# A change to a kernel

A Trainium2 kernel in raw Bass. Each change is traced through the code before it is run; then its result is given, and at the end why.

## The inputs

From the reference program:

~~~python
kernel_name = 'mk_vit_tower_d2_tok_img768_r4_514183'
~~~

The reference program's inputs, by name, type and shape:

~~~text
x: float32 [16, 3, 96, 96]
L0_tok_W_proj: float32 [192, 768]
L0_tok_b_proj: float32 [192]
L0_attn_w_qkv: float32 [192, 576]
L0_attn_w_out: float32 [192, 192]
L0_attn_b_out: float32 [192]
L0_attn_ln_g: float32 [192]
L0_attn_ln_b: float32 [192]
L0_ffn_phi: float32 [192, 64, 1]
L0_ffn_scale: float32 [1]
L0_ffn_w1: float32 [64, 192, 768]
L0_ffn_b1: float32 [64, 768]
L0_ffn_w2: float32 [64, 768, 192]
L0_ffn_b2: float32 [64, 192]
L1_attn_in_proj_w: float32 [384, 192]
L1_attn_x_proj_w: float32 [44, 192]
L1_attn_dt_proj_w: float32 [192, 12]
L1_attn_dt_proj_b: float32 [192]
L1_attn_A_log: float32 [192, 16]
L1_attn_D_param: float32 [192]
L1_attn_out_proj_w: float32 [192, 384]
L1_attn_conv_x_w: float32 [192, 1, 4]
L1_attn_conv_z_w: float32 [192, 1, 4]
L1_ffn_ln_gamma: float32 [192]
L1_ffn_ln_beta: float32 [192]
L1_ffn_router_w: float32 [192, 8]
L1_ffn_w1: float32 [8, 192, 768]
L1_ffn_w2: float32 [8, 768, 192]
~~~

## The kernel

This version passes the check below. Parts that the changes do not touch are left out, as marked.

~~~python
import numpy as np
import concourse.bass as bass
from concourse import mybir
from contextlib import ExitStack
B, L, D = 16, 36, 192
T = B * L
PD = 768
H = D // 2
NH, HD = 12, 16
NE, FF = 64, 768
NS, DTR, TAPS = 16, 12, 4
NX, TOPK = 8, 2
LN_EPS = 1e-5
LOG1P_MAX = 0.125
LOG1P = (0.15590593948099316, -0.2454479896579373, 0.3331359025735257, -0.4999969678046037, 0.9999999925054689)
RSQRT_GUESS = float(0x5F3759DF)
PAIR = 2 * L
NT = T // PAIR
KP = PD // 128
QUAD = 4
NQ = NE // QUAD
RING = 4
ROUNDS = NQ // RING
NFT = 3
KF = FF // 128
HALF = B // 2
TH = HALF * L
CC = D // 64
XD = DTR + 2 * NS
NG = 4
TT = 5
TP = TT * 128
LAST = T - (TT - 1) * 128
C_ID, C_HEAD, C_VM, C_BM, C_IOTA = 0, 128, 134, 326, 328
C_W = 336
W_QKV, W_OUT, W_PHI, W_RT, W_PHIS = 0, 3 * D, 4 * D, 4 * D + NE, 4 * D + NE + NX
W_W = 4 * D + NE + NX
R_BP, R_LG, R_LB, R_FG, R_FB = range(5)
K_CX, K_CZ, K_D, K_DT, K_AL, K_SC = 0, 12, 24, 27, 30, 78
K_W = 79
S_IN, S_XP, S_DT, S_OUT = 0, 768, 1032, 1416
S_W = S_OUT + 2 * CC * D
def build_tower(nc, patches, w_patch, consts, half_w, rows, cols, b1t, b2n, scan_w, w1q, w2q, f1, f2, out):
    fp32 = mybir.dt.float32
    ALU = mybir.AluOpType
    ACT = mybir.ActivationFunctionType
    AX = mybir.AxisListType.X
    ds = bass.ds
    MULT, ADD, SUB, MAX = ALU.mult, ALU.add, ALU.subtract, ALU.max
    ctx = ExitStack()
    with ctx:
        def sb(name, shape, dt=fp32):
            return ctx.enter_context(nc.sbuf_tensor(name, shape, dt))
        def sem(name):
            return ctx.enter_context(nc.semaphore(name))
# ... lines 56 to 59 left out
        cst = sb("cst", [128, C_W])
        ident = cst[:, C_ID:C_ID + 128]
# ... lines 62 to 66 left out
        hA = sb("hA", [PAIR, NT, D])
        ones = sb("ones", [128, 128])
        phin = sb("phin", [128, 2, NE])
        bn = sb("bn", [128, NT, 6])
        mv = sb("mv", [128, NT, 2])
        rs = [sb(f"rs{k}", [128, 64]) for k in range(5)]
        mxs = sb("mxs", [128, 4, NH])
        ar = sb("ar", [128, 10264])
        pat = ring[3][:, 0:KP * T].rearrange("p (k t) -> p k t", k=KP)
        wpa = ring[3][:, KP * T:KP * (T + D)].rearrange("p (k d) -> p k d", k=KP)
        def view(first, end, pattern=None, rows_=128, **kw):
            v = ar[0:rows_, first:end]
            return v.rearrange(pattern, **kw) if pattern else v
        xn = view(0, 1536, "p (t d) -> p t d", rows_=PAIR, t=NT)
        ysn = view(0, 1536, "p (t d) -> p t d", t=NT)
        xT = view(1536, 2688, "p (k t) -> p k t", k=2)
        TQ = T + 28
# ... lines 84 to 89 left out
        vbd = [view(8152 + 384 * n, 8536 + 384 * n, "p (b d) -> p b d", b=2) for n in range(2)]
        osb = view(8920, 9112)
        oT = view(9112, 10264, "p (k t) -> p k t", k=2)
        XS = view(1536, 4608, "p (a c e b) -> p a c e b", a=NE // 2, c=3, e=2)
        Lc = view(4608, 5120, "p (t n) -> p t n", rows_=PAIR, t=NT)
        Ld = view(5120, 5696, "p (b m) -> p b m", rows_=NE, b=B)
        cbd = view(5696, 6720, "p (t b n) -> p t b n", rows_=PAIR, t=NT, b=2)
        dbd = view(6720, 7744, "p (t b n) -> p t b n", rows_=PAIR, t=NT, b=2)
        cT = view(9216, 9792, "p (t m) -> p t m", t=NT)
        XSq = [view(9792 + 192 * n, 9984 + 192 * n, "p (a c m) -> p a c m", a=2, c=3) for n in range(2)]
        hs = [view(7680 + 384 * n, 8064 + 384 * n) for n in range(2)]
        hb = view(8448, 8832, "p (t g b) -> p t g b", t=NFT, g=8)
        hg = view(8832, 9216, "p (t g b) -> p t g b", t=NFT, g=8)
        ysb = view(5696, 5696 + RING * D, "p (s d) -> p s d", s=RING)
# ... lines 104 to 109 left out
        def slot1(n, p=128):
            o1[0] += n
            return ring[1][0:p, o1[0] - n:o1[0]]
# ... lines 113 to 126 left out
        GW = NG * TH
# ... lines 128 to 139 left out
        ps = [ctx.enter_context(nc.psum_tensor(f"ps{k}", [128, 512], fp32)) for k in range(8)]
# ... lines 141 to 150 left out
        (dve_step, act_step, pool_step, embedded, xn_ready, x_turned, xT_ready) = map(sem, (
            "dve_step", "act_step", "pool_step", "embedded", "xn_ready", "x_turned", "xT_ready"))
# ... lines 153 to 172 left out
            "down_done", "expert_added"))
        ys_dram = nc.dram_tensor("ys_dram", (NE, B, D), fp32, kind="Internal").ap()
        NUNIT = (NS // NG) * CC
        PADS = 8
        COMB = (0, 1, 4, 5)
        SO = (0, 1, 2, 6, 7)
        block = ctx.enter_context(nc.Block())
        @block.sync
        def _(sp_):
            for k in range(3):
                sp_.dma_start(wpa[:, 2 * k:2 * k + 2, :], w_patch[:, 2 * k:2 * k + 2, :]).then_inc(patch_loaded[k], 16)
                sp_.dma_start(pat[:, 2 * k:2 * k + 2, :], patches[:, 2 * k:2 * k + 2, :]).then_inc(patch_loaded[k], 16)
            sp_.dma_start(row[:, :, :], rows).then_inc(row_loaded, 16)
# ... lines 186 to 189 left out
            def load_quad(s, quad):
                sp_.dma_start(ring[s][:, 0:W1N], w1q[quad, :, :]).then_inc(w1_loaded[s], 16)
                sp_.dma_start(ring[s][:, W1N:2 * W1N], w2q[quad, :, :]).then_inc(w2_loaded[s], 16)
            def store_ys(s, quad):
                sp_.wait_ge(ys_ready, quad + 1)
                for q in range(QUAD):
                    p0 = 32 * q + B * (q % 2)
                    sp_.dma_start(ys_dram[ds(QUAD * quad + q, 1), :, :].rearrange("a b d -> (a b) d"), ysb[p0:p0 + B, s, :]).then_inc(ys_stored[s], 16)
            def load_ys(n0, n1):
                for s in range(RING):
                    sp_.wait_ge(ys_stored[s], 16 * n1 // RING)
                for odd in range(2):
                    sp_.dma_start(ysn[64 * odd + n0:64 * odd + n1, :, :], ys_dram[n0:n1, odd:B:2, :]).then_inc(ys_moved, 16)
# ... lines 203 to 225 left out
            for t in range(NT):
                a, end = PAIR * t, PAIR * (t + 1)
                while a < end:
                    m = min(end, (a // 128 + 1) * 128) - a
                    sp_.dma_start(hB[a % 128:a % 128 + m, a // 128, :], hA[a - PAIR * t:a - PAIR * t + m, t, :]).then_inc(resid_moved, 16)
                    a += m
                    n += 1
# ... lines 233 to 242 left out
        NMOVE = 0
# ... lines 244 to 248 left out
        YMOVE = 4
        @block.gpsimd
        def _(gp):
            gp.memset(ones[:, :], 1.0).then_inc(padded, 1)
            gp.wait_ge(padded, 1)
            for first, end, value in ((1536, 3896, 1.0), (9112, 10264, 1.0), (5048, 5912, 0.0), (5912, 6776, 1.0), (7640, 8152, 1.0), (8152, 8920, 0.0)):
                gp.memset(ar[96:128, first:end], value).then_inc(padded, 1)
            gp.wait_ge(padded, PADS - 1)
            gp.memset(qT[0:H, :, T:TQ], 0.0).then_inc(padded, 1)
# ... lines 258 to 260 left out
            def pool_link(ins):
                nonlocal steps
                ins.then_inc(pool_step, 1)
                steps += 1
                gp.wait_ge(pool_step, steps)
            def add_attention(g):
                two = slice(2 * g, 2 * g + 2)
                gp.wait_ge(an_ready, g + 1)
                pool_link(nc.gpsimd.tensor_tensor(xn[:, two, :], xn[:, two, :], row[0:PAIR, R_LG:R_LG + 1, :].to_broadcast([PAIR, 2, D]), MULT))
                pool_link(nc.gpsimd.tensor_tensor(xn[:, two, :], xn[:, two, :], row[0:PAIR, R_LB:R_LB + 1, :].to_broadcast([PAIR, 2, D]), ADD))
                nc.gpsimd.tensor_tensor(hA[:, two, :], hA[:, two, :], xn[:, two, :], ADD).then_inc(h1_ready, 1)
            gp.wait_ge(qk_saved, 8)
            for t in range(NT):
                if t == 6:
                    add_attention(0)
                if t >= 1:
                    gp.wait_ge(scores_done, t)
                for g in range(2):
                    ins = nc.gpsimd.tensor_tensor(
                        kbd[0:H, g, :, :],
                        kT[:, g:g + 1, PAIR * t:PAIR * (t + 1)].to_broadcast([H, 6, PAIR]),
                        cst[0:H, C_HEAD:C_HEAD + 6].rearrange("p (h a) -> p h a", a=1).to_broadcast([H, 6, PAIR]), MULT)
                ins.then_inc(kbd_ready, 1)
            for g in range(1, NT // 2):
                add_attention(g)
            gp.wait_ge(lc_done, 1)
            gp.memset(XS[:, :, :, :, :], 0.0).then_inc(xs_zero, 1)
            gp.wait_ge(xs_ready, 4)
            gp.tensor_copy(XSq[0], XS[:, 0:2, :, :, :].rearrange("p a c e b -> p a c (e b)")).then_inc(xsq_ready, 1)
            gp.tensor_copy(XSq[1], XS[:, 2:4, :, :, :].rearrange("p a c e b -> p a c (e b)")).then_inc(xsq_ready, 1)
            with gp.Fori(0, (NQ - 2) // 2) as r:
                for s in range(2):
                    gp.wait_ge(h_done, 2 * r + s + 1)
                    gp.tensor_copy(XSq[s], XS[:, ds(4 * r + (4 + 2 * s), 2), :, :, :].rearrange("p a c e b -> p a c (e b)")).then_inc(xsq_ready, 1)
            gp.wait_ge(xsq_ready, NQ)
            gp.memset(ar[96:128, 1536:2688], 1.0).then_inc(xT_padded, 1)
            for n in range(2 * NS):
                if n in (0, 30):
# ... lines 299 to 324 left out
        def _(act):
            A = nc.scalar.activation
            act.dma_start(cst[:, :], consts).then_inc(cst_loaded, 16)
            def save_turned(n0, tiles):
                for t in tiles:
                    act.wait_ge(x_turned, n0 + t + 1)
                    A(xT[0:H, :, PAIR * t:PAIR * (t + 1)], ps[t][0:H, 0:2 * PAIR].rearrange("p (k t) -> p k t", k=2), ACT.Copy).then_inc(xT_ready, 1)
            def triple(t):
                if t >= 2:
                    act.wait_ge(v_done, t - 1)
                for k in range(2):
                    ins = A(xR[t % 2][0:H, k, :, :, :], xT[0:H, k, PAIR * t:PAIR * (t + 1)].rearrange("p (b a l) -> p b a l", b=2, a=1).to_broadcast([H, 2, 3, L]), ACT.Copy)
                ins.then_inc(xR_ready, 1)
            act.wait_ge(padded, PADS)
            for half in range(2):
                save_turned(0, range(4 * half, 4 * half + 4))
                for c in (0, 2):
                    n = 4 * half + c
                    act.wait_ge(qk_done, n + 1)
                    A((qT if c < 2 else kT)[0:H, c % 2, half * TH:(half + 1) * TH], ps[n][0:H, 0:TH], ACT.Copy).then_inc(qk_saved, 1)
            act.wait_ge(xT_ready, NT)
            triple(0)
            for i in range(NT + 2):
                if 1 <= i <= NT:
                    t = i - 1
                    act.wait_ge(p_turned, t + 1)
                    if t >= 1:
                        act.wait_ge(av_done, t)
                    A(pT[0:3 * L], ps[2][0:3 * L, :].rearrange("p (g t) -> p g t", g=4), ACT.Copy).then_inc(pT_ready, 1)
                if i + 1 < NT:
                    triple(i + 1)
                if i < NT:
                    act.wait_ge(shifted, i + 1)
                    A(prob[i % 2], prob[i % 2], ACT.Exp, scale=HD ** -0.5).then_inc(exp_done, 1)
                if 2 <= i < NT + 2:
                    t = i - 2
                    act.wait_ge(o_turned, t + 1)
                    A(oT[0:H, :, PAIR * t:PAIR * (t + 1)].rearrange("p k (b l) -> p k b l", b=2),
                      ps[5][0:H, 0:256].rearrange("p (k b l) -> p k b l", k=2, b=2)[:, :, :, 0:L], ACT.Copy).then_inc(oT_ready, 1)
            save_turned(NT, range(NT))
            act.wait_ge(sm_shift, 1)
            A(Ld, Ld, ACT.Exp).then_inc(sm_exp, 1)
            act.wait_ge(sm_shift, 2)
            A(Lc, Lc, ACT.Exp).then_inc(sm_exp, 1)
            act.wait_ge(xs_zero, 1)
            for n, (p0, p1, bank, c, e) in enumerate(((0, 128, 0, 0, 0), (0, 64, 1, 1, 0), (64, 128, 1, 1, 1), (0, 128, 2, 2, 1))):
                act.wait_ge(xs_done, 4)
                A(XS[p0:p1, :, c, e, :].rearrange("p a b -> p b a"), ps[bank][p0:p1, :].rearrange("p (b a) -> p b a", b=B), ACT.Copy).then_inc(xs_ready, 1)
            for n in range(2):
                act.wait_ge(c_turned, n + 1)
                A(cT[:, 4 * n:4 * n + 4, :], ps[6 + n][:, 0:4 * PAIR].rearrange("p (t m) -> p t m", t=4), ACT.Copy).then_inc(cT_ready, 1)
            with act.Fori(0, ROUNDS) as r:
                for s in range(RING):
                    act.wait_ge(h_done, RING * r + s + 1)
                    A(hs[s % 2], ps[s % 2][:, 0:NFT * 128], ACT.Copy).then_inc(h_saved, 1)
                    act.wait_ge(b1_added, RING * r + s + 1)
                    A(hg, hb, ACT.Gelu).then_inc(gelu_done, 1)
            save_turned(2 * NT, range(NT))
            A(negA, col[:, K_AL:K_AL + CC * NS], ACT.Exp).then_inc(act_step, 1)
            for c in range(CC):
                act.wait_ge(in_done, CC + c + 1)
                A(zr[:, c, :, :], ps[CC + c][:, 0:TH].rearrange("p (b l) -> p b l", b=HALF), ACT.Copy).then_inc(z_saved, 1)
            for c in range(CC):
                act.wait_ge(conv_ready, c + 1)
                A(u[:, c, :, :], u[:, c, :, :], ACT.Silu).then_inc(u_ready, 1)
            act.wait_ge(xd_done, 1)
            A(xd, ps[6][0:2 * XD, 0:TH], ACT.Copy).then_inc(xd_saved, 1)
            act.wait_ge(sp_t, 1)
            A(sp[1], sp[0], ACT.Abs).then_inc(sp_act, 1)
            act.wait_ge(sp_act, 1)
            A(sp[1], sp[1], ACT.Exp, scale=-1.0).then_inc(sp_act, 1)
            act.wait_ge(sp_act, 2)
            A(delta, sp[1], ACT.Ln, bias=1.0).then_inc(sp_act, 1)
            bc = [0]
            def save_bc(upto):
                while bc[0] < upto:
                    n = bc[0]
                    act.wait_ge(bc_done, n + 1)
                    A((Bb if n % 2 == 0 else Cb)[:, n // 2, :], ps[6 + n % 2][:, 0:TH], ACT.Copy).then_inc(bc_saved, 1)
                    bc[0] += 1
            act.wait_ge(dA_zeroed, 2)
# ... lines 406 to 421 left out
            for half in range(2):
                p0 = 64 * half
                A(ybd[p0:p0 + 64, CC:2 * CC, half * TH:(half + 1) * TH], zc[p0:p0 + 64, :, :, :].rearrange("p c b l -> p c (b l)"), ACT.Silu).then_inc(z_ready, 1)
            for t in range(TT):
                act.wait_ge(tk_turned, t + 1)
                A(tkT[0:H, :, 128 * t:128 * (t + 1)], ps[t][0:H, 0:256].rearrange("p (k t) -> p k t", k=2), ACT.Copy).then_inc(tkT_ready, 1)
            act.wait_ge(rt_shift, 1)
            A(rt[1], rt[0], ACT.Exp).then_inc(rt_exp, 1)
            with act.Fori(0, NX // 2) as r:
                for s in range(2):
# ... lines 432 to 436 left out
        def _(dve):
            V = nc.vector
            chain = [0]
            def link(ins):
                ins.then_inc(dve_step, 1)
                chain[0] += 1
                dve.wait_ge(dve_step, chain[0])
            def rsqrt(p, n, first=0):
                z, t, y = (rs[k][0:p, first:first + n] for k in (0, 4, 3))
                link(V.tensor_scalar(y.bitcast(mybir.dt.int32), z.bitcast(mybir.dt.int32), -0.5, RSQRT_GUESS, MULT, ADD))
                for _ in range(3):
                    link(V.tensor_tensor(t, y, y, MULT))
                    link(V.scalar_tensor_tensor(out=t, in0=t, scalar=-0.5, in1=z, op0=MULT, op1=MULT))
                    link(V.scalar_tensor_tensor(out=y, in0=t, scalar=1.5, in1=y, op0=ADD, op1=MULT))
            def statistics(x, p, t0, n):
                for t in range(n):
                    ins = V.bn_stats(bn[0:p, t0 + t, :], x[:, t, :])
                link(ins)
                for t in range(n):
                    ins = V.bn_aggr(mv[0:p, t0 + t, :], bn[0:p, t0 + t, :])
                link(ins)
            def deviations(x, p, t0, n):
                statistics(x, p, t0, n)
                link(V.tensor_scalar(rs[0][0:p, t0:t0 + n], mv[0:p, t0:t0 + n, 1], LN_EPS, None, ADD))
                rsqrt(p, n, t0)
            def deviations_twice(x, p, t0, n, first, scale, op, value):
                statistics(x, p, t0, n)
                var, z, r = mv[0:p, t0:t0 + n, 1], rs[0][0:p, first:first + n], rs[4][0:p, first:first + n]
                link(V.tensor_scalar(z, var, LN_EPS, None, ADD))
                link(V.reciprocal(r, z))
                link(V.scalar_tensor_tensor(out=r, in0=r, scalar=scale, in1=var, op0=MULT, op1=MULT))
                link(V.tensor_scalar(rs[0][0:p, first + n:first + 2 * n], r, value, None, op))
                rsqrt(p, 2 * n, first)
            def normalise(dst, x, p, t0, n, first=None):
                first = t0 if first is None else first
                for t in range(n):
                    yield V.tensor_scalar(dst[:, t, :], x[:, t, :], mv[0:p, t0 + t, 0:1], rs[3][0:p, first + t:first + t + 1], SUB, MULT)
            def norm_in_halves(produce):
                n = NT // 2
                for half in range(2):
                    four = slice(half * n, (half + 1) * n)
                    produce(half)
                    deviations(hA[:, four, :], PAIR, half * n, n)
                    for ins in normalise(xn[:, four, :], hA[:, four, :], PAIR, half * n, n):
                        ins.then_inc(xn_ready, 1)
            def rowof(k, p, n):
                return row[0:p, k:k + 1, :].to_broadcast([p, n, D])
            dve.wait_ge(row_loaded, 16)
            def embedding(half):
                for t in range(4 * half, 4 * half + 4):
                    dve.wait_ge(embedded, t + 1)
                    ins = V.tensor_tensor(hA[:, t, :], ps[t][0:PAIR, 0:D], row[0:PAIR, R_BP, :], ADD)
                link(ins)
            norm_in_halves(embedding)
            dve.wait_ge(hw_loaded, 16)
            phi = hw[:, :, W_PHI:W_PHI + NE]
            V.tensor_tensor(phin[:, :, :], phi, phi, MULT).then_inc(phi_sq, 1)
            dve.wait_ge(padded, PADS)
            for half in range(2):
                for c in (1, 3):
                    n = 4 * half + c
                    dve.wait_ge(qk_done, n + 1)
                    V.tensor_copy((qT if c < 2 else kT)[0:H, c % 2, half * TH:(half + 1) * TH], ps[n][0:H, 0:TH]).then_inc(qk_saved, 1)
            for i in range(NT + 4):
                if i < NT:
                    dve.wait_ge(v_done, i + 1)
                    if i >= 2:
                        dve.wait_ge(av_done, i - 1)
                    V.tensor_tensor(vbd[i % 2][0:3 * L], ps[3][0:3 * L, 0:2 * D].rearrange("p (b d) -> p b d", b=2),
                                    cst[0:3 * L, C_VM:C_VM + D].rearrange("p (a d) -> p a d", a=1).to_broadcast([3 * L, 2, D]), MULT).then_inc(vbd_ready, 1)
                    dve.wait_ge(scores_done, i + 1)
                    s3 = ps[i % 2][:, 0:NH * L].rearrange("p (h k) -> p h k", h=NH)
                    link(V.tensor_reduce(mxs[:, 0, :], s3, AX, MAX))
                    if i >= 2:
                        dve.wait_ge(p_turned, i - 1)
                    V.tensor_tensor(prob[i % 2], s3, mxs[:, 0, :].rearrange("p (h a) -> p h a", a=1).to_broadcast([128, NH, L]), SUB).then_inc(shifted, 1)
                if i == 1:
                    dve.wait_ge(phi_sum, 1)
# ... lines 515 to 517 left out
                    link(V.tensor_scalar(rs[3][:, 0:NE], rs[3][:, 0:NE], col[:, K_SC:K_SC + 1], None, MULT))
                    V.tensor_tensor(phin[:, :, :], phi, rs[3][:, 0:NE].rearrange("p (a n) -> p a n", a=1).to_broadcast([128, 2, NE]), MULT).then_inc(phi_ready, 1)
                g = (i - 4) // 2
                if 1 <= i <= NT:
# ... lines 522 to 525 left out
                    V.tensor_tensor(osb.rearrange("p (h d) -> p h d", h=NH), ps[4][:, 0:D].rearrange("p (h d) -> p h d", h=NH),
                                    mxs[:, 2 + t % 2, :].rearrange("p (h a) -> p h a", a=1).to_broadcast([128, NH, HD]), MULT).then_inc(o_ready, 1)
                if i >= 4 and i % 2 == 0:
                    dve.wait_ge(y_done, 2 * g + 2)
                    y2 = ps[6 + g % 2][0:PAIR, 0:2 * D].rearrange("p (t d) -> p t d", t=2)
                    deviations(y2, PAIR, 2 * g, 2)
                    for ins in normalise(xn[:, 2 * g:2 * g + 2, :], y2, PAIR, 2 * g, 2):
                        pass
                    ins.then_inc(an_ready, 1)
                if i < NT:
                    dve.wait_ge(exp_done, i + 1)
                    link(V.tensor_reduce(mxs[:, 1, :], prob[i % 2], AX, ADD))
                    link(V.reciprocal(mxs[:, 2 + i % 2, :], mxs[:, 1, :]))
                if i >= 5 and i % 2 == 1:
                    dve.wait_ge(h1_ready, g + 1)
                    h2t, first = hA[:, 2 * g:2 * g + 2, :], NT + 4 * g
                    deviations_twice(h2t, PAIR, 2 * g, 2, first, float(D), MAX, 1e-24)
                    both = rs[3][0:PAIR, first:first + 2]
                    link(V.tensor_tensor(both, rs[3][0:PAIR, first + 2:first + 4], both, MULT))
                    for ins in normalise(xn[:, 2 * g:2 * g + 2, :], h2t, PAIR, 2 * g, 2, first=first):
                        ins.then_inc(xn_ready, 1)
            dve.wait_ge(ld_done, 2)
            mxd, smd = rs[0][0:NE, 0:B], rs[1][0:NE, 0:B]
            for half in range(2):
                bs = slice(half * HALF, (half + 1) * HALF)
                l3 = ps[half][0:NE, 0:TH].rearrange("p (b m) -> p b m", b=HALF)
                link(V.tensor_reduce(mxd[:, bs], l3, AX, MAX))
                ins = V.tensor_tensor(Ld[:, bs, :], l3, mxd[:, bs].rearrange("p (b a) -> p b a", a=1).to_broadcast([NE, HALF, L]), SUB)
            ins.then_inc(sm_shift, 1)
            dve.wait_ge(lc_done, 1)
            mxc, smc = rs[2][0:PAIR, 0:NT], rs[3][0:PAIR, 0:NT]
            l3 = ps[2][0:PAIR, :].rearrange("p (t n) -> p t n", t=NT)
            link(V.tensor_reduce(mxc, l3, AX, MAX))
            V.tensor_tensor(Lc, l3, mxc.rearrange("p (t a) -> p t a", a=1).to_broadcast([PAIR, NT, NE]), SUB).then_inc(sm_shift, 1)
            dve.wait_ge(sm_exp, 1)
            link(V.tensor_reduce(smd, Ld, AX, ADD))
            link(V.reciprocal(smd, smd))
            V.tensor_tensor(Ld, Ld, smd.rearrange("p (b a) -> p b a", a=1).to_broadcast([NE, B, L]), MULT).then_inc(d_ready, 1)
            dve.wait_ge(d_turned, 1)
            for b in range(2):
                ins = V.tensor_scalar(dbd[:, :, b, :], ps[3][0:PAIR, :].rearrange("p (t n) -> p t n", t=NT), cst[0:PAIR, C_BM + b:C_BM + b + 1], None, MULT)
            ins.then_inc(dbd_ready, 1)
            dve.wait_ge(sm_exp, 2)
            link(V.tensor_reduce(smc, Lc, AX, ADD))
            link(V.reciprocal(smc, smc))
            link(V.tensor_tensor(Lc, Lc, smc.rearrange("p (t a) -> p t a", a=1).to_broadcast([PAIR, NT, NE]), MULT))
            for b in range(2):
                ins = V.tensor_scalar(cbd[:, :, b, :], Lc, cst[0:PAIR, C_BM + b:C_BM + b + 1], None, MULT)
            ins.then_inc(c_ready, 1)
            dve.wait_ge(bias_loaded, 32)
            dve.wait_ge(cT_ready, 2)
            def quad_steps(r):
                for s in range(RING):
                    dve.wait_ge(h_turned, RING * r + s + 1)
                    V.tensor_tensor(hb.rearrange("p t g b -> p (t g) b"), ps[2 + s % 2][:, 0:NFT * 128].rearrange("p (g b) -> p g b", b=B),
                                    b1[:, ds(RING * r + s, 1), :, :].rearrange("p a t g -> p (a t g)").rearrange("p (g a) -> p g a", a=1).to_broadcast([128, NFT * 8, B]), ADD).then_inc(b1_added, 1)
                    dve.wait_ge(ys_done, RING * r + s + 1)
                    if not (isinstance(r, int) and r == 0):
                        dve.wait_ge(ys_stored[s], 16 * QUAD * r)
                    V.tensor_copy(ysb[:, s, :], ps[4 + s % 2][:, 0:D]).then_inc(ys_ready, 1)
# ... lines 586 to 588 left out
            def combined(half):
                for k in range(2 * half, 2 * half + 2):
                    dve.wait_ge(comb_done, k + 1)
                    ins = V.tensor_tensor(hA[:, 2 * k:2 * k + 2, :], ps[COMB[k]][0:PAIR, 0:2 * D].rearrange("p (t d) -> p t d", t=2), hA[:, 2 * k:2 * k + 2, :], ADD)
                ins.then_inc(hA_ready, 1)
                dve.wait_ge(hA_ready, half + 1)
            norm_in_halves(combined)
            dve.wait_ge(act_step, 1)
            V.tensor_scalar(negA, negA, -1.0, None, MULT).then_inc(negA_ready, 1)
            for c in range(CC):
                dve.wait_ge(in_done, c + 1)
# ... lines 600 to 603 left out
                link(V.scalar_tensor_tensor(out=u[:, c, :, 0:L - 1], in0=src[:, :, 1:L], scalar=w[2], in1=u[:, c, :, 0:L - 1], op0=MULT, op1=ADD))
                V.scalar_tensor_tensor(out=u[:, c, :, 0:L - 2], in0=src[:, :, 2:L], scalar=w[3], in1=u[:, c, :, 0:L - 2], op0=MULT, op1=ADD).then_inc(conv_ready, 1)
            for c in range(CC):
                dve.wait_ge(dt_done, c + 1)
# ... lines 608 to 616 left out
            link(V.copy_predicated(delta, du.bitcast(mybir.dt.uint32), sp[2]))
            V.scalar_tensor_tensor(out=delta, in0=sp[0], scalar=0.0, in1=delta, op0=MAX, op1=ADD).then_inc(delta_ready, 1)
            dve.wait_ge(delta_ready, 1)
            dve.wait_ge(u_ready, CC)
            link(V.tensor_tensor(du, delta, u.rearrange("p c b l -> p c (b l)"), MULT))
            for k in range(NUNIT):
# ... lines 623 to 625 left out
                dve.wait_ge(dA_ready, k + 1)
                V.tensor_tensor_scan(hst[k % 2], dA[k % 2], dBu[k % 2], 0.0, MULT, ADD).then_inc(scan_done, 1)
                dve.wait_ge(scan_done, k + 1)
                if k >= 2:
# ... lines 630 to 653 left out
            link(V.tensor_tensor(tk, tk, rowof(R_FG, 128, TT), MULT))
            V.tensor_tensor(tk, tk, rowof(R_FB, 128, TT), ADD).then_inc(tk_ready, 1)
            dve.wait_ge(logit_done, 1)
            lg = ps[5][:, 0:TT * NX].rearrange("p (t e) -> p t e", t=TT)
            m5, s5 = mxs[:, 0, 0:TT], mxs[:, 1, 0:TT]
            def wide(x, n=NX):
                return x.rearrange("p (t a) -> p t a", a=1).to_broadcast([128, TT, n])
            link(V.tensor_reduce(m5, lg, AX, MAX))
            V.tensor_tensor(rt[0], lg, wide(m5), SUB).then_inc(rt_shift, 1)
            dve.wait_ge(rt_exp, 1)
            link(V.tensor_reduce(s5, rt[1], AX, ADD))
# ... lines 665 to 683 left out
            with dve.Fori(0, NX // 2) as r:
                for s in range(2):
                    for t in range(TT):
                        p = 128 if t < TT - 1 else LAST
                        dve.wait_ge(down_done, 2 * TT * r + (TT * s + t + 1))
                        V.scalar_tensor_tensor(out=hB[0:p, t, :], in0=ps[3 + t][0:p, 0:D], scalar=gates[0:p, t, ds(2 * r + s, 1)], in1=hB[0:p, t, :],
                                               op0=MULT, op1=ADD).then_inc(expert_added, 1)
        @block.tensor
        def _(pe):
            mm, tr = nc.tensor.matmul, nc.tensor.transpose
            for k in range(KP):
                if k % 2 == 0:
                    pe.wait_ge(patch_loaded[k // 2], 32)
                for t in range(NT):
                    ins = mm(ps[t][0:PAIR, 0:D], pat[:, k, PAIR * t:PAIR * (t + 1)], wpa[:, k, :], start=(k == 0), stop=(k == KP - 1))
                    if k == KP - 1:
                        ins.then_inc(embedded, 1)
            def turn_tokens(n0, tiles=range(NT)):
                for t in tiles:
                    pe.wait_ge(xn_ready, n0 + t + 1)
                    for k in range(2):
                        ins = tr(ps[t][0:H, k * PAIR:(k + 1) * PAIR], xn[:, t, k * H:(k + 1) * H], ident[0:PAIR, 0:PAIR])
                    ins.then_inc(x_turned, 1)
# ... lines 707 to 709 left out
            for half in range(2):
                turn_tokens(0, range(4 * half, 4 * half + 4))
                pe.wait_ge(xT_ready, 4 * half + 4)
                for c in range(4):
                    for k in range(2):
# ... lines 715 to 721 left out
            for i in range(NT + 3):
                if i >= 3:
# ... lines 724 to 727 left out
                    if t >= 4 and t % 2 == 0:
                        pe.wait_ge(an_ready, t // 2 - 1)
                    for k in range(2):
                        ins = mm(ps[6 + t // 2 % 2][0:PAIR, t % 2 * D:(t % 2 + 1) * D], oT[:, k, PAIR * t:PAIR * (t + 1)], hw[:, k, W_OUT:W_OUT + D], start=(k == 0), stop=(k == 1))
# ... lines 732 to 748 left out
                if i < NT:
# ... lines 750 to 752 left out
                    for b in range(2):
                        t0 = PAIR * i + L * b
                        for g in range(2):
                            ins = mm(ps[i % 2][64 * b:64 * b + 64, g * 6 * L:(g + 1) * 6 * L], qT[:, g, t0:t0 + 64], kbd[:, g, :, b * L:(b + 1) * L], start=True, stop=True)
                    ins.then_inc(scores_done, 1)
                if 1 <= i <= NT:
                    t = i - 1
# ... lines 760 to 769 left out
                    pe.wait_ge(o_ready, t + 1)
                    if t >= 1:
                        pe.wait_ge(oT_ready, t)
                    for k in range(2):
                        ins = tr(ps[5][0:H, k * 128:(k + 1) * 128], osb[:, k * H:(k + 1) * H], ident)
                    ins.then_inc(o_turned, 1)
            turn_tokens(NT)
            pe.wait_ge(xT_ready, 2 * NT)
            for half in range(2):
                for k in range(2):
                    ins = mm(ps[half][0:NE, 0:TH], phin[:, k, :], xT[:, k, half * TH:(half + 1) * TH], start=(k == 0), stop=(k == 1))
                ins.then_inc(ld_done, 1)
            for t in range(NT):
                for k in range(2):
                    ins = mm(ps[2][0:PAIR, t * NE:(t + 1) * NE], xT[:, k, PAIR * t:PAIR * (t + 1)], phin[:, k, :], start=(k == 0), stop=(k == 1))
            ins.then_inc(lc_done, 1)
            pe.wait_ge(d_ready, 1)
            for t in range(NT):
                ins = tr(ps[3][0:PAIR, t * NE:(t + 1) * NE], Ld[:, 2 * t:2 * t + 2, :].rearrange("p b m -> p (b m)"), ident[0:NE, 0:NE])
            ins.then_inc(d_turned, 1)
            pe.wait_ge(dbd_ready, 1)
            for bank, p0, m, d0, e in ((0, 0, 128, 0, 0), (1, 0, 64, 128, 0), (1, 64, 64, 0, 1), (2, 0, 128, 64, 1)):
                for t in range(NT):
                    ins = mm(ps[bank][p0:p0 + m, t * NE:(t + 1) * NE], xn[:, t, d0:d0 + m], dbd[:, t, :, e:NE:2], start=True, stop=True)
                ins.then_inc(xs_done, 1)
            pe.wait_ge(c_ready, 1)
            for t in range(NT):
                ins = tr(ps[6 + t // 4][:, (t % 4) * PAIR:(t % 4 + 1) * PAIR], cbd[:, t, :, :].rearrange("p b n -> p (b n)"), ident[0:PAIR, 0:PAIR])
                if t % 4 == 3:
                    ins.then_inc(c_turned, 1)
            pe.wait_ge(cT_ready, 2)
            with pe.Fori(0, ROUNDS) as r:
                for s in range(RING):
                    pe.wait_ge(w1_loaded[s], 16 * r + 16)
                    pe.wait_ge(xsq_ready, RING * r + s + 1)
                    for c in range(3):
                        for j in range(4):
                            a, fh = j // 2, j % 2
# ... lines 808 to 817 left out
                            for q in range(QUAD):
                                a = q // 2
                                g0 = 4 * a + 2 * fh
                                ins = mm(ps[4 + s % 2][32 * q:32 * q + 32, 0:D], hg[:, t, g0:g0 + 2, :].rearrange("p g b -> p (g b)"), w2s[s][:, q, fh * NFT + t, :],
                                         start=(fh == 0 and t == 0), stop=(fh == 1 and t == NFT - 1))
                    ins.then_inc(ys_done, 1)
            pe.wait_ge(ys_moved, 16 * YMOVE)
            for t in range(NT):
                dst = ps[COMB[t // 2]][0:PAIR, (t % 2) * D:(t % 2 + 1) * D]
                mm(dst, cT[:, t, :], b2[:, :], start=True, stop=False)
                ins = mm(dst, cT[:, t, :], ysn[:, t, :], start=False, stop=True)
                if t % 2:
                    ins.then_inc(comb_done, 1)
            turn_tokens(2 * NT)
            pe.wait_ge(xT_padded, 1)
            pe.wait_ge(xT_ready, 3 * NT)
            pe.wait_ge(scan_w_loaded, 16)
            for c in range(2 * CC):
# ... lines 836 to 844 left out
            for c in range(CC):
                mm(ps[c][:, 0:TH], w_dt[:, c, :], xd, start=True, stop=True).then_inc(dt_done, 1)
            def spread(n):
                if n == 0:
                    pe.wait_ge(sel_ready, 1)
                if n >= 2:
                    pe.wait_ge(bc_saved, n - 1)
                mm(ps[6 + n % 2][:, 0:TH], sel[n], xd, start=True, stop=True).then_inc(bc_done, 1)
            sent = 0
            for k in range(NUNIT + 1):
# ... lines 855 to 892 left out
            def up(s, rnd, e):
                pe.wait_ge(f1_loaded[s], 16 * rnd + 16)
                for n in range(12):
                    f, half = n // 2, n % 2
                    if not (isinstance(e, int) and e == 0 and n < 3):
                        pe.wait_ge(silu_done, 12 * e + (n - 2))
                    for k in range(2):
                        ins = mm(ps[n % 3][:, 0:TH], f1s[s][:, k, f * 128:(f + 1) * 128], tkT[:, k, half * TH:(half + 1) * TH], start=(k == 0), stop=(k == 1))
                    ins.then_inc(up_done, 1)
# ... lines 902 to 923 left out
def layouts(x, L0_tok_W_proj, L0_tok_b_proj, L0_attn_w_qkv, L0_attn_w_out, L0_attn_b_out, L0_attn_ln_g, L0_attn_ln_b,
# ... lines 925 to 928 left out
    C = np.ascontiguousarray
    def halves(w, row=None):
        out = np.zeros((128, 2, w.shape[1]), f4)
        out[0:H] = w.reshape(2, H, -1).transpose(1, 0, 2)
        if row is not None:
            out[H, 1] = row
        return out
# ... lines 936 to 946 left out
    def by_channel(w):
        w = w.reshape(CC, 64, -1).transpose(1, 0, 2).reshape(64, -1)
        return np.concatenate([w, w])
# ... lines 950 to 957 left out
    for half in range(2):
# ... lines 959 to 970 left out
def kernel(**inputs):
    import concourse.bacc as bacc
    from concourse.bass_utils import run_bass_kernel_spmd
    nc = bacc.Bacc("TRN2", target_bir_lowering=False, num_devices=1)
    arrays = layouts(**{k: np.asarray(v) for k, v in inputs.items()})
    names = {k: f"in_{k}_dram" for k in arrays}
    args = {k: nc.dram_tensor(names[k], a.shape, mybir.dt.from_np(a.dtype), kind="ExternalInput").ap() for k, a in arrays.items()}
    out = nc.dram_tensor("out_dram", (T, D), mybir.dt.float32, kind="ExternalOutput").ap()
    build_tower(nc, out=out, **args)
    r = run_bass_kernel_spmd(nc, [{names[k]: a for k, a in arrays.items()}], core_ids=[0])
    return r.results[0]["out_dram"].reshape(B, L, D)
~~~

## The check

Each version is built for the chip and then run in the instruction-level simulator with its race detector on. The run must end, and the outputs must be finite and agree with the reference within bounds. A version can fail by a data race, a semaphore race, a deadlock, NaN or inf, wrong values, a read of memory that it has not written, or a refusal by the build. The simulator fills memory that was never written with NaN and refuses most reads of bytes that still belong to an earlier tile.

## Change 1, to the kernel above

~~~diff
--- before.py
+++ after.py
@@ -93,8 +93,8 @@
         XS = view(1536, 4608, "p (a c e b) -> p a c e b", a=NE // 2, c=3, e=2)
         Lc = view(4608, 5120, "p (t n) -> p t n", rows_=PAIR, t=NT)
         Ld = view(5120, 5696, "p (b m) -> p b m", rows_=NE, b=B)
-        cbd = view(5696, 6720, "p (t b n) -> p t b n", rows_=PAIR, t=NT, b=2)
-        dbd = view(6720, 7744, "p (t b n) -> p t b n", rows_=PAIR, t=NT, b=2)
+        cbd = view(6464, 7488, "p (t b n) -> p t b n", rows_=PAIR, t=NT, b=2)
+        dbd = view(8192, 9216, "p (t b n) -> p t b n", rows_=PAIR, t=NT, b=2)
         cT = view(9216, 9792, "p (t m) -> p t m", t=NT)
         XSq = [view(9792 + 192 * n, 9984 + 192 * n, "p (a c m) -> p a c m", a=2, c=3) for n in range(2)]
         hs = [view(7680 + 384 * n, 8064 + 384 * n) for n in range(2)]
@@ -176,6 +176,11 @@
         PADS = 8
         COMB = (0, 1, 4, 5)
         SO = (0, 1, 2, 6, 7)
+        XS_PARTS = ((0, 0, 128, 0, 0), (1, 0, 64, 128, 0), (1, 64, 64, 0, 1), (2, 0, 128, 64, 1))
+        def slot_inputs(half, n):
+            c, p0, m, _, e = XS_PARTS[n]
+            bs = slice(half * HALF, (half + 1) * HALF)
+            return (XS[p0:p0 + m, :, c, e, bs].rearrange("p a b -> p b a"), ps[4 + c][p0:p0 + m, half * 4 * NE:(half + 1) * 4 * NE].rearrange("p (b a) -> p b a", b=HALF))
         block = ctx.enter_context(nc.Block())
         @block.sync
         def _(sp_):
@@ -281,11 +286,14 @@
                         kT[:, g:g + 1, PAIR * t:PAIR * (t + 1)].to_broadcast([H, 6, PAIR]),
                         cst[0:H, C_HEAD:C_HEAD + 6].rearrange("p (h a) -> p h a", a=1).to_broadcast([H, 6, PAIR]), MULT)
                 ins.then_inc(kbd_ready, 1)
-            for g in range(1, NT // 2):
+            for g in range(1, NT // 2 - 1):
                 add_attention(g)
-            gp.wait_ge(lc_done, 1)
-            gp.memset(XS[:, :, :, :, :], 0.0).then_inc(xs_zero, 1)
-            gp.wait_ge(xs_ready, 4)
+            gp.wait_ge(scores_done, NT)
+            gp.wait_ge(h1_ready, 3)
+            gp.memset(ar[:, 2688:4608], 0.0).then_inc(xs_zero, 1)
+            gp.wait_ge(lc_done, 2)
+            gp.memset(ar[:, 1536:2688], 0.0).then_inc(xs_zero, 1)
+            gp.wait_ge(xs_ready, 8)
             gp.tensor_copy(XSq[0], XS[:, 0:2, :, :, :].rearrange("p a c e b -> p a c (e b)")).then_inc(xsq_ready, 1)
             gp.tensor_copy(XSq[1], XS[:, 2:4, :, :, :].rearrange("p a c e b -> p a c (e b)")).then_inc(xsq_ready, 1)
             with gp.Fori(0, (NQ - 2) // 2) as r:
@@ -362,23 +370,30 @@
                     A(oT[0:H, :, PAIR * t:PAIR * (t + 1)].rearrange("p k (b l) -> p k b l", b=2),
                       ps[5][0:H, 0:256].rearrange("p (k b l) -> p k b l", k=2, b=2)[:, :, :, 0:L], ACT.Copy).then_inc(oT_ready, 1)
             save_turned(NT, range(NT))
-            act.wait_ge(sm_shift, 1)
-            A(Ld, Ld, ACT.Exp).then_inc(sm_exp, 1)
-            act.wait_ge(sm_shift, 2)
+            for half in range(2):
+                act.wait_ge(sm_shift, half + 1)
+                bs = slice(half * HALF, (half + 1) * HALF)
+                A(Ld[:, bs, :], Ld[:, bs, :], ACT.Exp).then_inc(sm_exp, 1)
+            act.wait_ge(xs_zero, 2)
+            for half in range(2):
+                for n in (0, 1):
+                    act.wait_ge(xs_done, 4 * half + n + 1)
+                    dst, src = slot_inputs(half, n)
+                    A(dst, src, ACT.Copy).then_inc(xs_ready, 1)
+            act.wait_ge(sm_shift, 3)
             A(Lc, Lc, ACT.Exp).then_inc(sm_exp, 1)
-            act.wait_ge(xs_zero, 1)
-            for n, (p0, p1, bank, c, e) in enumerate(((0, 128, 0, 0, 0), (0, 64, 1, 1, 0), (64, 128, 1, 1, 1), (0, 128, 2, 2, 1))):
-                act.wait_ge(xs_done, 4)
-                A(XS[p0:p1, :, c, e, :].rearrange("p a b -> p b a"), ps[bank][p0:p1, :].rearrange("p (b a) -> p b a", b=B), ACT.Copy).then_inc(xs_ready, 1)
-            for n in range(2):
-                act.wait_ge(c_turned, n + 1)
-                A(cT[:, 4 * n:4 * n + 4, :], ps[6 + n][:, 0:4 * PAIR].rearrange("p (t m) -> p t m", t=4), ACT.Copy).then_inc(cT_ready, 1)
-            with act.Fori(0, ROUNDS) as r:
+            def hidden(r):
                 for s in range(RING):
                     act.wait_ge(h_done, RING * r + s + 1)
                     A(hs[s % 2], ps[s % 2][:, 0:NFT * 128], ACT.Copy).then_inc(h_saved, 1)
                     act.wait_ge(b1_added, RING * r + s + 1)
                     A(hg, hb, ACT.Gelu).then_inc(gelu_done, 1)
+            hidden(0)
+            for n in range(2):
+                act.wait_ge(c_turned, n + 1)
+                A(cT[:, 4 * n:4 * n + 4, :], ps[6 + n][:, 0:4 * PAIR].rearrange("p (t m) -> p t m", t=4), ACT.Copy).then_inc(cT_ready, 1)
+            with act.Fori(1, ROUNDS) as r:
+                hidden(r)
             save_turned(2 * NT, range(NT))
             A(negA, col[:, K_AL:K_AL + CC * NS], ACT.Exp).then_inc(act_step, 1)
             for c in range(CC):
@@ -491,13 +506,21 @@
             dve.wait_ge(hw_loaded, 16)
             phi = hw[:, :, W_PHI:W_PHI + NE]
             V.tensor_tensor(phin[:, :, :], phi, phi, MULT).then_inc(phi_sq, 1)
+            def unit_rows(t0, n):
+                dve.wait_ge(h1_ready, min((t0 + n) // 2, 3))
+                first = NT + 2 * t0
+                deviations_twice(hA[:, t0:t0 + n, :], PAIR, t0, n, first, float(D), MAX, 1e-24)
+                both = rs[3][0:PAIR, first:first + n]
+                link(V.tensor_tensor(both, rs[3][0:PAIR, first + n:first + 2 * n], both, MULT))
+                for ins in normalise(xn[:, t0:t0 + n, :], hA[:, t0:t0 + n, :], PAIR, t0, n, first=first):
+                    ins.then_inc(xn_ready, 1)
             dve.wait_ge(padded, PADS)
             for half in range(2):
                 for c in (1, 3):
                     n = 4 * half + c
                     dve.wait_ge(qk_done, n + 1)
                     V.tensor_copy((qT if c < 2 else kT)[0:H, c % 2, half * TH:(half + 1) * TH], ps[n][0:H, 0:TH]).then_inc(qk_saved, 1)
-            for i in range(NT + 4):
+            for i in range(NT + 3):
                 if i < NT:
                     dve.wait_ge(v_done, i + 1)
                     if i >= 2:
@@ -536,36 +559,50 @@
                     dve.wait_ge(exp_done, i + 1)
                     link(V.tensor_reduce(mxs[:, 1, :], prob[i % 2], AX, ADD))
                     link(V.reciprocal(mxs[:, 2 + i % 2, :], mxs[:, 1, :]))
-                if i >= 5 and i % 2 == 1:
-                    dve.wait_ge(h1_ready, g + 1)
-                    h2t, first = hA[:, 2 * g:2 * g + 2, :], NT + 4 * g
-                    deviations_twice(h2t, PAIR, 2 * g, 2, first, float(D), MAX, 1e-24)
-                    both = rs[3][0:PAIR, first:first + 2]
-                    link(V.tensor_tensor(both, rs[3][0:PAIR, first + 2:first + 4], both, MULT))
-                    for ins in normalise(xn[:, 2 * g:2 * g + 2, :], h2t, PAIR, 2 * g, 2, first=first):
-                        ins.then_inc(xn_ready, 1)
-            dve.wait_ge(ld_done, 2)
+                if i >= 7 and i % 2 == 1:
+                    unit_rows(i - 7, 2)
+            two = slice(NT - 2, NT)
+            link(V.tensor_tensor(xn[:, two, :], xn[:, two, :], rowof(R_LG, PAIR, 2), MULT))
+            link(V.tensor_tensor(xn[:, two, :], xn[:, two, :], rowof(R_LB, PAIR, 2), ADD))
+            link(V.tensor_tensor(hA[:, two, :], hA[:, two, :], xn[:, two, :], ADD))
+            unit_rows(NT // 2, NT // 2)
             mxd, smd = rs[0][0:NE, 0:B], rs[1][0:NE, 0:B]
-            for half in range(2):
+            def dispatch_shift(half):
+                dve.wait_ge(ld_done, half + 1)
                 bs = slice(half * HALF, (half + 1) * HALF)
                 l3 = ps[half][0:NE, 0:TH].rearrange("p (b m) -> p b m", b=HALF)
                 link(V.tensor_reduce(mxd[:, bs], l3, AX, MAX))
-                ins = V.tensor_tensor(Ld[:, bs, :], l3, mxd[:, bs].rearrange("p (b a) -> p b a", a=1).to_broadcast([NE, HALF, L]), SUB)
-            ins.then_inc(sm_shift, 1)
-            dve.wait_ge(lc_done, 1)
+                V.tensor_tensor(Ld[:, bs, :], l3, mxd[:, bs].rearrange("p (b a) -> p b a", a=1).to_broadcast([NE, HALF, L]), SUB).then_inc(sm_shift, 1)
+            def dispatch_divide(half):
+                dve.wait_ge(sm_exp, half + 1)
+                bs = slice(half * HALF, (half + 1) * HALF)
+                link(V.tensor_reduce(smd[:, bs], Ld[:, bs, :], AX, ADD))
+                link(V.reciprocal(smd[:, bs], smd[:, bs]))
+                V.tensor_tensor(Ld[:, bs, :], Ld[:, bs, :], smd[:, bs].rearrange("p (b a) -> p b a", a=1).to_broadcast([NE, HALF, L]), MULT).then_inc(d_ready, 1)
+            def dispatch_save(half):
+                dve.wait_ge(d_turned, half + 1)
+                ts = slice(4 * half, 4 * half + 4)
+                for b in range(2):
+                    ins = V.tensor_scalar(dbd[:, ts, b, :], ps[3][0:PAIR, 4 * half * NE:4 * (half + 1) * NE].rearrange("p (t n) -> p t n", t=4), cst[0:PAIR, C_BM + b:C_BM + b + 1], None, MULT)
+                ins.then_inc(dbd_ready, 1)
+            dispatch_shift(0)
+            dispatch_divide(0)
+            dispatch_shift(1)
+            dispatch_save(0)
+            dispatch_divide(1)
+            dispatch_save(1)
             mxc, smc = rs[2][0:PAIR, 0:NT], rs[3][0:PAIR, 0:NT]
             l3 = ps[2][0:PAIR, :].rearrange("p (t n) -> p t n", t=NT)
+            dve.wait_ge(lc_done, 2)
             link(V.tensor_reduce(mxc, l3, AX, MAX))
             V.tensor_tensor(Lc, l3, mxc.rearrange("p (t a) -> p t a", a=1).to_broadcast([PAIR, NT, NE]), SUB).then_inc(sm_shift, 1)
-            dve.wait_ge(sm_exp, 1)
-            link(V.tensor_reduce(smd, Ld, AX, ADD))
-            link(V.reciprocal(smd, smd))
-            V.tensor_tensor(Ld, Ld, smd.rearrange("p (b a) -> p b a", a=1).to_broadcast([NE, B, L]), MULT).then_inc(d_ready, 1)
-            dve.wait_ge(d_turned, 1)
-            for b in range(2):
-                ins = V.tensor_scalar(dbd[:, :, b, :], ps[3][0:PAIR, :].rearrange("p (t n) -> p t n", t=NT), cst[0:PAIR, C_BM + b:C_BM + b + 1], None, MULT)
-            ins.then_inc(dbd_ready, 1)
-            dve.wait_ge(sm_exp, 2)
+            dve.wait_ge(xs_zero, 2)
+            for half in range(2):
+                for n in (2, 3):
+                    dve.wait_ge(xs_done, 4 * half + n + 1)
+                    dst, src = slot_inputs(half, n)
+                    V.tensor_copy(dst, src).then_inc(xs_ready, 1)
+            dve.wait_ge(sm_exp, 3)
             link(V.tensor_reduce(smc, Lc, AX, ADD))
             link(V.reciprocal(smc, smc))
             link(V.tensor_tensor(Lc, Lc, smc.rearrange("p (t a) -> p t a", a=1).to_broadcast([PAIR, NT, NE]), MULT))
@@ -573,7 +610,6 @@
                 ins = V.tensor_scalar(cbd[:, :, b, :], Lc, cst[0:PAIR, C_BM + b:C_BM + b + 1], None, MULT)
             ins.then_inc(c_ready, 1)
             dve.wait_ge(bias_loaded, 32)
-            dve.wait_ge(cT_ready, 2)
             def quad_steps(r):
                 for s in range(RING):
                     dve.wait_ge(h_turned, RING * r + s + 1)
@@ -773,32 +809,39 @@
                     for k in range(2):
                         ins = tr(ps[5][0:H, k * 128:(k + 1) * 128], osb[:, k * H:(k + 1) * H], ident)
                     ins.then_inc(o_turned, 1)
-            turn_tokens(NT)
-            pe.wait_ge(xT_ready, 2 * NT)
-            for half in range(2):
+            def slot_logits(half):
+                turn_tokens(NT, range(4 * half, 4 * half + 4))
+                pe.wait_ge(xT_ready, NT + 4 * half + 4)
                 for k in range(2):
                     ins = mm(ps[half][0:NE, 0:TH], phin[:, k, :], xT[:, k, half * TH:(half + 1) * TH], start=(k == 0), stop=(k == 1))
                 ins.then_inc(ld_done, 1)
-            for t in range(NT):
-                for k in range(2):
-                    ins = mm(ps[2][0:PAIR, t * NE:(t + 1) * NE], xT[:, k, PAIR * t:PAIR * (t + 1)], phin[:, k, :], start=(k == 0), stop=(k == 1))
-            ins.then_inc(lc_done, 1)
-            pe.wait_ge(d_ready, 1)
-            for t in range(NT):
-                ins = tr(ps[3][0:PAIR, t * NE:(t + 1) * NE], Ld[:, 2 * t:2 * t + 2, :].rearrange("p b m -> p (b m)"), ident[0:NE, 0:NE])
-            ins.then_inc(d_turned, 1)
-            pe.wait_ge(dbd_ready, 1)
-            for bank, p0, m, d0, e in ((0, 0, 128, 0, 0), (1, 0, 64, 128, 0), (1, 64, 64, 0, 1), (2, 0, 128, 64, 1)):
-                for t in range(NT):
-                    ins = mm(ps[bank][p0:p0 + m, t * NE:(t + 1) * NE], xn[:, t, d0:d0 + m], dbd[:, t, :, e:NE:2], start=True, stop=True)
-                ins.then_inc(xs_done, 1)
-            pe.wait_ge(c_ready, 1)
-            for t in range(NT):
-                ins = tr(ps[6 + t // 4][:, (t % 4) * PAIR:(t % 4 + 1) * PAIR], cbd[:, t, :, :].rearrange("p b n -> p (b n)"), ident[0:PAIR, 0:PAIR])
-                if t % 4 == 3:
-                    ins.then_inc(c_turned, 1)
-            pe.wait_ge(cT_ready, 2)
-            with pe.Fori(0, ROUNDS) as r:
+            def token_logits(half):
+                for t in range(4 * half, 4 * half + 4):
+                    for k in range(2):
+                        ins = mm(ps[2][0:PAIR, t * NE:(t + 1) * NE], xT[:, k, PAIR * t:PAIR * (t + 1)], phin[:, k, :], start=(k == 0), stop=(k == 1))
+                ins.then_inc(lc_done, 1)
+            def turn_dispatch(half):
+                pe.wait_ge(d_ready, half + 1)
+                for t in range(4 * half, 4 * half + 4):
+                    ins = tr(ps[3][0:PAIR, t * NE:(t + 1) * NE], Ld[:, 2 * t:2 * t + 2, :].rearrange("p b m -> p (b m)"), ident[0:NE, 0:NE])
+                ins.then_inc(d_turned, 1)
+            def dispatch(half):
+                pe.wait_ge(dbd_ready, half + 1)
+                for c, p0, m, d0, e in XS_PARTS:
+                    for t in range(4 * half, 4 * half + 4):
+                        ins = mm(ps[4 + c][p0:p0 + m, t * NE:(t + 1) * NE], xn[:, t, d0:d0 + m], dbd[:, t, :, e:NE:2], start=True, stop=True)
+                    ins.then_inc(xs_done, 1)
+            slot_logits(0)
+            token_logits(0)
+            slot_logits(1)
+            turn_dispatch(0)
+            token_logits(1)
+            dispatch(0)
+            turn_dispatch(1)
+            dispatch(1)
+            pe.wait_ge(sm_shift, 3)
+            pe.wait_ge(xs_ready, 8)
+            def experts(r):
                 for s in range(RING):
                     pe.wait_ge(w1_loaded[s], 16 * r + 16)
                     pe.wait_ge(xsq_ready, RING * r + s + 1)
@@ -821,6 +864,15 @@
                                 ins = mm(ps[4 + s % 2][32 * q:32 * q + 32, 0:D], hg[:, t, g0:g0 + 2, :].rearrange("p g b -> p (g b)"), w2s[s][:, q, fh * NFT + t, :],
                                          start=(fh == 0 and t == 0), stop=(fh == 1 and t == NFT - 1))
                     ins.then_inc(ys_done, 1)
+            experts(0)
+            pe.wait_ge(c_ready, 1)
+            for t in range(NT):
+                ins = tr(ps[6 + t // 4][:, (t % 4) * PAIR:(t % 4 + 1) * PAIR], cbd[:, t, :, :].rearrange("p b n -> p (b n)"), ident[0:PAIR, 0:PAIR])
+                if t % 4 == 3:
+                    ins.then_inc(c_turned, 1)
+            with pe.Fori(1, ROUNDS) as r:
+                experts(r)
+            pe.wait_ge(cT_ready, 2)
             pe.wait_ge(ys_moved, 16 * YMOVE)
             for t in range(NT):
                 dst = ps[COMB[t // 2]][0:PAIR, (t % 2) * D:(t % 2 + 1) * D]
~~~

### Trace

1. Hunks, in order.
- `cbd` moves to 6464:7488 and `dbd` to 8192:9216 of `ar`.
- `XS_PARTS` and `slot_inputs` are new. Dispatch banks become `ps[4]`, `ps[5]`, `ps[6]`, and each half takes 256 columns.
- Pool: `add_attention(3)` is dropped. The XS memset splits in two, on `scores_done`, `h1_ready`, `lc_done`, and `xs_ready` becomes 8.
- ACT: exp of `Ld` per half, four slot copies, `hidden(0)` peeled, `cT` copies after it.
- DVE: `unit_rows`, loop bound NT+3, the last pair's gain, bias and residual add on DVE, dispatch softmax in halves, four slot copies, `cT_ready` wait removed.
- PE: logits, turns and dispatch in halves, `experts(0)` peeled, `cbd` transposes after it.

2. Does the new `cbd` meet live data? `ysb` is 5696:6464, `hs[0]` starts at 7680, and `cbd` ends at 7488. During the first expert round the `cbd` bytes belong to nobody else. The attention scratch there is finished before `ld_done`. No overlap in time.

3. Does the new `dbd` meet live data? It covers `hs[1]` (8064:8448), `hb`, `hg` and the first columns of `oT` (9112 on). The `oT` readers are PE matmuls that precede the logits. `hs[1]` is written after `h_done`, which PE posts after both dispatches; matmuls complete in program order. `dbd` ends where `cT` begins, at 9216. This closes.

4. Is the early memset of 2688:4608 safe? The padding offsets give `qT` as 2688:3896 and `kT` from 3896. Their last readers are the scores matmuls, covered by `gp.wait_ge(scores_done, NT)`, and Pool's own `kbd` products, which those scores consumed. `Lc` starts at 4608. The xT part, 1536:2688, waits for `lc_done` 2, which follows every read of `xT` by the logits. Closed.

5. Counts for the unit rows. DVE runs i = 0..10. Even i of 4, 6, 8, 10 serve g = 0..3, so all four pairs of y are normalised. Odd i of 7 and 9 run `unit_rows(0, 2)` and `unit_rows(2, 2)`, and `unit_rows(4, 4)` follows. That is 2+2+4 = 8 increments of `xn_ready`, as turn_tokens(NT) needs. Scratch columns are 8:12, 12:16 and 16:24 of 64. The waits on `h1_ready` are 1, 2 and min(4, 3) = 3, and Pool now posts 3. These agree.

6. Deadlock? DVE shift 0 needs `ld_done` 1. Exp 0 on ACT gives `sm_exp` 1, divide 0 gives `d_ready` 1, PE turns, and save 0 gives `dbd_ready` 1. PE's `slot_logits(1)` needs only `xn_ready` 16, already posted. `xs_zero` 2 needs `lc_done` 2, which PE posts before `dispatch(0)`. PE waits for `sm_shift` 3 and `xs_ready` 8, both reachable; `experts(0)` needs no `c_ready`, and ACT reaches `c_turned` only after `hidden(0)`. No cycle in the printed lines. Part of `experts` is left out and is not guessed at.

7. The last pair on DVE. At i = 10, g = 3 the code runs
`for ins in normalise(xn[:, 2 * g:2 * g + 2, :], y2, ...): pass` and then `ins.then_inc(an_ready, 1)`.
This writes `xn` tiles 6 and 7. At i = 10 neither `if i < NT` nor `i % 2 == 1` applies, so the loop ends. The next DVE instruction is
`link(V.tensor_tensor(xn[:, two, :], xn[:, two, :], rowof(R_LG, PAIR, 2), MULT))` with `two` = 6:8.
Is there a wait between them? `link` waits only after its own instruction. `an_ready` reaches 4, and the printed waits on it are Pool's `gp.wait_ge(an_ready, g + 1)`, now called for g = 0..2, and PE's. DVE never waits for it. Before the change, Pool read these tiles behind `an_ready` 4; that wait went with `add_attention(3)`.
Does queue order cover the read? The Trainium skill states that the Vector engine's DRAIN does not make a same-engine read after write safe: a tile's tail read by the next instruction came back stale without a semaphore. Elsewhere this kernel waits on its own semaphore in that position, as with `dve.wait_ge(delta_ready, 1)` and `dve.wait_ge(hA_ready, half + 1)`. The read of tile 7, and of tile 6, is therefore unordered on every schedule: a race.

8. Dispatch banks. `dispatch(0)` writes columns 0:256 of `ps[4..6]` and `dispatch(1)` columns 256:512 of the same banks and partitions. `dispatch(1)` waits only for `dbd_ready` 2. ACT reads `ps[4][0:128, 0:256]` after `xs_done` 1 and `xs_zero` 2, and nothing holds PE until `xs_ready` counts that copy. DVE reads `ps[5][64:128]` and `ps[6]` for half 0 after posting `dbd_ready` 2, so PE may be writing those banks too. The PSUM page of the Trainium skill counts any two engines in one bank and quadrant as a collision even at disjoint columns. This is a second unordered pair.

9. Is `ps[3]` exposed the same way? `turn_dispatch(1)` follows PE's wait for `dbd_ready` 1, posted by the save that reads the first half. That bank is ordered.

10. Within `ps[5]`, ACT copies partitions 0:64 and DVE 64:128. Those are different quadrants, so the two readers do not collide. `ps[2]` is read only after `lc_done` 2, with no later write before `sm_shift` 3. `ps[6]` and `ps[7]` for the `cbd` transposes come after `xs_ready` 8. These hold.

11. Weighing. The build has no visible objection and no wait is unreachable. The unguarded DVE read of `xn[:, 6:8]` right behind its writer is certain and is met first in program order. The shared dispatch banks follow as a possible bank conflict. Both are of one kind, so the forecast is a data race reported by the detector.

Verdict before the run: it fails with a data race (chance of passing: 4 in 100).

### Result

The version failed with a data race.

~~~text
RaceCondition: Single-core race (core 0)
READ(ar) without proper synchronization with prior op WRITE(ar) which is DVE instruction #229, but this READ is only synchronized with DVE instructions through #228.
Prior Instruction I-1446 : DVE TensorScalarPtr wait:S[dve_step]>=150 out=[dt.float32@ar_set+1152:[[10264, 72], [1, 192]]] in=[dt.float32@ps7_set:[[512, 72], [1, 192]], dt.float32@mv_set+12:[[16, 72], [1, 1]], dt.float32@rs3_set+6:[[64, 72], [1, 1]]] op0=AluOpType.subtract reverse0=False op1=AluOpType.mult reverse1=False apply_transpose=False is_tensor_scalar_addr=False is_scalar_tensor_tensor=False is_tensor_tensor_scan=False negate_second_output=False 
Current Instruction I-1448 : DVE TensorTensor out=[dt.float32@ar_set+1152:[[10264, 72], [1, 384]]] in=[dt.float32@ar_set+1152:[[10264, 72], [1, 384]], dt.float32@row_set+192:[[960, 72], [0, 2], [1, 192]]] op=AluOpType.mult  update:S[dve_step]++1
~~~

## Trying a fix

Step 7 found it. Offset 1152 of `ar` is `xn` tile 6; I-1446 (DVE #229) writes it, and I-1448, the `R_LG` product, is ordered only through #228. `an_ready` 4, posted by tile 7's write, covers both. The second edit orders step 8's shared banks.

~~~diff
--- before.py
+++ after.py
@@ -563,4 +563,5 @@
                     unit_rows(i - 7, 2)
             two = slice(NT - 2, NT)
+            dve.wait_ge(an_ready, NT // 2)
             link(V.tensor_tensor(xn[:, two, :], xn[:, two, :], rowof(R_LG, PAIR, 2), MULT))
             link(V.tensor_tensor(xn[:, two, :], xn[:, two, :], rowof(R_LB, PAIR, 2), ADD))
@@ -839,4 +840,5 @@
             dispatch(0)
             turn_dispatch(1)
+            pe.wait_ge(xs_ready, 4)
             dispatch(1)
             pe.wait_ge(sm_shift, 3)
~~~

`an_ready` gets four increments, the last before the new wait, so tiles 6 and 7 are complete. Exactly four slot copies can precede `dispatch(1)`, since half 1 needs `xs_done` 5; their waits need only `turn_dispatch(1)`, `lc_done` 2 and `xs_zero` 2, all reachable. The remaining risk is the left-out part of `experts`, now also called with a plain 0, and scratch whose offsets are not printed. Chance of passing: 77 in 100.

The patched version passed the check.

The run confirms that the patched version passes; it was not run on a chip. The `an_ready` wait cures the reported race. The `xs_ready` wait, which no run tested alone, orders step 8's banks and gives up the overlap of `dispatch(1)` with the first half's copies. The forecast's "need only" is false: those copies also wait for `xs_done` 1 to 4, which `dispatch(0)` posts. It left `experts` open as left-out code.

## Why change 1 failed

The rule comes from the message: a DVE read of bytes that an earlier DVE instruction wrote needs proper synchronization with that instruction. In the passing kernel Pool did this step in `add_attention(3)`, behind `gp.wait_ge(an_ready, g + 1)`.

Chip harm is unclear (not run). The Vector page of the Trainium skill measured stale tails under an immediately following reader and says that one intervening DVE op removes the effect. Tile 6 has one such op. Tile 7 has none, but the reader goes through 192 columns before reaching it.

The trace in hindsight. The trace's forecast was right. Step 7 decided it, and its account holds. It left out the page's remark that one intervening DVE op removes the stale read, which bears on tile 6 on a chip.

One sentence of step 6 is wrong. It says that `slot_logits(1)` needs only `xn_ready` 16, yet the code also has `pe.wait_ge(xT_ready, NT + 4 * half + 4)`, which needs ACT's copies of the turned tiles. ACT makes those in `save_turned(NT, range(NT))` before the exp of `Ld`, so no cycle arises. The step said that part of `experts` is left out.

Step 3's list for `dbd` is inexact: the range 8192:9216 takes only 8192:8448 of `hs[1]`, and it also meets `vbd` (8152:8920) and `osb` (8920:9112), which the step does not name.

Step 8's shared banks, `ps[4]` to `ps[6]`, were not tested by the failing run, which stopped earlier. The patched version orders them, so its pass does not show whether the check would have reported them.

To carry over. When work moves from another engine onto the engine that produced its input, check that a wait before the read still covers the producer's write, on whichever semaphore. On the Vector engine, program order does not replace the wait that went with the removed block.
